# Conditioning prologue in `prepare`: modulation rows turned on chip instead of through DRAM, with loads and engine work reordered

A Trainium2 kernel in raw Bass, reviewed for correctness before it was run.

## The reference

~~~python
import numpy as np
import jax
import jax.numpy as jnp
def _softmax(x, axis=-1):
    return jax.nn.softmax(x, axis=axis)
def _gelu(x):
    return jax.nn.gelu(x, approximate=True)
def _silu(x):
    return jax.nn.silu(x)
def _sigmoid(x):
    return jax.nn.sigmoid(x)
def _layernorm(x, axis=-1, eps=1e-05):
    m = jnp.mean(x, axis=axis, keepdims=True)
    v = jnp.var(x, axis=axis, keepdims=True)
    return (x - m) / jnp.sqrt(v + eps)
def _scatter_add(tgt, idx, src, axis=0):
    return tgt.at[idx].add(src)
def _segment_sum(src, seg, n):
    return jax.ops.segment_sum(src, seg, n)
kernel_name = 'mk_adaln_d1_jaxref_r4_15fa87'
def setup_inputs(seed: int=0):
    np.random.seed(seed)
    _w = jnp.asarray
    def _L0_attn_setup():
        import jax, jax.numpy as jnp
        import numpy as np
        import math
        B, L, D, H = (32, 128, 1024, 32)
        HD = D // H
        key = jax.random.key(seed)
        ks = jax.random.split(key, 9)
        s = 1.0 / math.sqrt(D)
        return {'x': jax.random.normal(ks[0], (B, L, D), jnp.float32), 'Wq': jax.random.normal(ks[1], (D, D), jnp.float32) * s, 'bq': jax.random.normal(ks[2], (D,), jnp.float32) * s, 'Wk': jax.random.normal(ks[3], (D, D), jnp.float32) * s, 'bk': jax.random.normal(ks[4], (D,), jnp.float32) * s, 'Wv': jax.random.normal(ks[5], (D, D), jnp.float32) * s, 'bv': jax.random.normal(ks[6], (D,), jnp.float32) * s, 'Wo': jax.random.normal(ks[7], (D, D), jnp.float32) * s, 'bo': jax.random.normal(ks[8], (D,), jnp.float32) * s}
    _L0_attn_in = _L0_attn_setup()
    def _L0_ffn_setup():
        import jax, jax.numpy as jnp
        import numpy as np
        LORA_SCALE = 16.0 / jnp.sqrt(16.0)
        TOP_K = 2
        key = jax.random.key(seed)
        k1, k2, k3, k4 = jax.random.split(key, 4)
        B_, S, D, O, E, R = (4, 512, 1024, 1024, 4, 16)
        x = jax.random.normal(k1, (B_, S, D), dtype=jnp.float32)
        router_w = jax.random.normal(k2, (E, D), dtype=jnp.float32) * 0.02
        A = jax.random.normal(k3, (E, R, D), dtype=jnp.float32) * 0.02
        B = jax.random.normal(k4, (O,), dtype=jnp.float32)
        B = jax.random.normal(k4, (E, O, R), dtype=jnp.float32) * 0.02
        return {'x': x, 'router_w': router_w, 'A': A, 'B': B}
    _L0_ffn_in = _L0_ffn_setup()
    _L0_c = _w((lambda *s: np.random.randn(*s).astype(np.float32) * 0.05)(4, 1024))
    _L0_wmod = _w((lambda *s: np.random.randn(*s).astype(np.float32) * 0.05)(1024, 6 * 1024) * 1024 ** (-0.5))
    _d = {'L0_attn_x': _L0_attn_in['x'], 'L0_attn_Wq': _L0_attn_in['Wq'], 'L0_attn_bq': _L0_attn_in['bq'], 'L0_attn_Wk': _L0_attn_in['Wk'], 'L0_attn_bk': _L0_attn_in['bk'], 'L0_attn_Wv': _L0_attn_in['Wv'], 'L0_attn_bv': _L0_attn_in['bv'], 'L0_attn_Wo': _L0_attn_in['Wo'], 'L0_attn_bo': _L0_attn_in['bo'], 'L0_ffn_router_w': _L0_ffn_in['router_w'], 'L0_ffn_A': _L0_ffn_in['A'], 'L0_ffn_B': _L0_ffn_in['B'], 'L0_c': _L0_c, 'L0_wmod': _L0_wmod}
    _x0 = _d['L0_attn_x']
    _d['L0_attn_x'] = jax.random.normal(jax.random.fold_in(jax.random.key(seed), 1), (4, 1024, 1024), dtype=_x0.dtype)
    del _x0
    return _d
def reference(L0_attn_x, L0_attn_Wq, L0_attn_bq, L0_attn_Wk, L0_attn_bk, L0_attn_Wv, L0_attn_bv, L0_attn_Wo, L0_attn_bo, L0_ffn_router_w, L0_ffn_A, L0_ffn_B, L0_c, L0_wmod):
    def _L0_attn_ref(x, Wq, bq, Wk, bk, Wv, bv, Wo, bo):
        import jax, jax.numpy as jnp
        import numpy as np
        import math
        B, L, D, H = (32, 128, 1024, 32)
        HD = D // H
        b, l, d = x.shape
        h, hd = (H, HD)
        q = (x @ Wq.T + bq).reshape(b, l, h, hd).transpose(0, 2, 1, 3)
        k = (x @ Wk.T + bk).reshape(b, l, h, hd).transpose(0, 2, 1, 3)
        v = (x @ Wv.T + bv).reshape(b, l, h, hd).transpose(0, 2, 1, 3)
        scores = jnp.einsum('bhqd,bhkd->bhqk', q, k) / math.sqrt(hd)
        causal = jnp.tril(jnp.ones((l, l), bool))
        scores = jnp.where(causal, scores, -jnp.inf)
        att = jax.nn.softmax(scores, axis=-1)
        out = jnp.einsum('bhqk,bhkd->bhqd', att, v)
        out = out.transpose(0, 2, 1, 3).reshape(b, l, d)
        return out @ Wo.T + bo
    def _L0_ffn_ref(x, router_w, A, B):
        import jax, jax.numpy as jnp
        import numpy as np
        LORA_SCALE = 16.0 / jnp.sqrt(16.0)
        TOP_K = 2
        D = x.shape[-1]
        flat = x.reshape(-1, D)
        logits = flat @ router_w.T
        topk_vals, topk_idx = jax.lax.top_k(logits, TOP_K)
        sparse = jnp.full_like(logits, -jnp.inf)
        rows = jnp.arange(logits.shape[0])[:, None]
        sparse = sparse.at[rows, topk_idx].set(topk_vals)
        gates = jax.nn.softmax(sparse, axis=-1)
        mid = jnp.einsum('tf,erf->ter', flat, A)
        all_deltas = jnp.einsum('ter,eor->teo', mid, B) * LORA_SCALE
        delta = jnp.einsum('te,teo->to', gates, all_deltas)
        return delta.reshape(*x.shape[:-1], -1)
    x = L0_attn_x
    mod = (_silu(L0_c) @ L0_wmod).reshape(L0_c.shape[0], 6, 1, -1)
    sa, ca, ga, sb, cb, gb = (mod[:, 0], mod[:, 1], mod[:, 2], mod[:, 3], mod[:, 4], mod[:, 5])
    ga = (2 * (ga >= 0) - 1) * jnp.maximum(jnp.abs(ga), 0.25)
    gb = (2 * (gb >= 0) - 1) * jnp.maximum(jnp.abs(gb), 0.25)
    h = _layernorm(x, axis=-1) * (1 + ca) + sa
    x = x + ga * _L0_attn_ref(h, L0_attn_Wq, L0_attn_bq, L0_attn_Wk, L0_attn_bk, L0_attn_Wv, L0_attn_bv, L0_attn_Wo, L0_attn_bo)
    h = _layernorm(x, axis=-1) * (1 + cb) + sb
    x = x + gb * _L0_ffn_ref(h, L0_ffn_router_w, L0_ffn_A, L0_ffn_B)
    return x
_drawn_inputs = setup_inputs
def setup_inputs(seed=0):
    import zlib
    import numpy as np
    out = dict(_drawn_inputs(seed))
    spreads = {}
    factors = {'L0_attn_bq': 61.738, 'L0_attn_bk': 64.0, 'L0_attn_bv': 6.779, 'L0_attn_bo': 7.477}
    for name, (base, spread) in spreads.items():
        noise = np.random.default_rng([zlib.crc32(name.encode()), seed]).standard_normal(out[name].shape)
        drawn = base * np.exp(spread * noise) if base else spread * noise
        out[name] = jnp.asarray(drawn.astype(out[name].dtype))
    for name, factor in factors.items():
        out[name] = (out[name] * factor).astype(out[name].dtype)
    return out
~~~

## The kernel before

This version passed the check below.

Parts that the change does not touch are left out, as marked.

~~~python
from contextlib import ExitStack
from itertools import zip_longest
import numpy as np
import concourse.bass as bass
from concourse import mybir
F32 = mybir.dt.float32
F32R = mybir.dt.float32r
BF16 = mybir.dt.bfloat16
ALU = mybir.AluOpType
ACT = mybir.ActivationFunctionType
AX = mybir.AxisListType
P = 128
BANK = 512
HEADS = 32
EPS = 1e-5
LORA_SCALE = 4.0
MASKED = -3.0e38
def wait_apart(eng, sem, value, tally):
    eng.wait_ge(sem, value)
    eng.sem_inc(tally, 1)
class Chain:
    def __init__(self, eng, sem, tally, base=0):
# ... lines 23 to 42 left out
def adaln_block(nc, x, Wq, bq, Wk, bk, Wv, bv, Wo, bo, router_w, lora_a, lora_b, c, wmod, out):
    NB, L, D = x.shape
    KT = D // P
    TT = L // P
    HD = D // HEADS
    HG = P // HD
    E, R, _ = lora_a.shape
    ER = E * R
    NR = ER + E
    QC = L // BANK
    NG = NB * KT
    SCALE = float(HD) ** -0.5
    QK_ROWS = 3 * HD
    SHIFT_ROW = QK_ROWS
    assert HD == 32 and L == 1024 and D == 1024
    gate_rows = nc.dram_tensor("gate_rows", [NB, 2, D], F32).ap()
    mod_rows = nc.dram_tensor("mod_rows", [NB, 6 * D], F32).ap()
    w_cols = nc.dram_tensor("w_cols", [3, KT, P, D], F32).ap()
    qk_split = nc.dram_tensor("qk_split", [NG, 4, P, L], F32).ap()
    v_tok = nc.dram_tensor("v_tok", [NG, P, TT, P], F32).ap()
    att_raw = nc.dram_tensor("att_raw", [NB, KT, P, L], F32).ap()
    att_sum = nc.dram_tensor("att_sum", [NB, KT, HG, L], F32).ap()
    att_inv = nc.dram_tensor("att_inv", [NB, KT, HG, L], F32).ap()
    with ExitStack() as top:
        def keep(name, shape, dt=F32):
            return top.enter_context(nc.sbuf_tensor(name, shape, dt))
        ident = keep("ident", [P, P])
        bias_col = keep("bias_col", [P, 3 * KT])
        mod1_col = keep("mod1_col", [P, NB * 2 * KT])
        silu_c = keep("silu_c", [P, KT, NB])
        down_t = keep("down_t", [P, KT, NR])
        up_t = keep("up_t", [2 * ER, D])
        tally = top.enter_context(nc.semaphore("tally"))
        with ExitStack() as early:
            def hold(name, shape, dt=F32):
                return early.enter_context(nc.sbuf_tensor(name, shape, dt))
            CT = BANK // P
# ... lines 80 to 88 left out
            x_loaded = [early.enter_context(nc.semaphore(f"x_loaded{i}")) for i in range(QC)]
# ... lines 90 to 93 left out
            with ExitStack() as weights:
                w_nat, w_raw = (weights.enter_context(nc.sbuf_tensor(n, [P, 3, KT * P], F32)) for n in ("w_nat", "w_raw4"))
                w_raw = w_raw[:].rearrange("p m (k n) -> p m k n", k=KT)
                weights_at = -(-nc.sbuf_base // 32) * 32
                w_hi, w_lo = (weights.enter_context(nc.sbuf_tensor(n, [P, 3, KT, P], F32R)) for n in ("w_hi2", "w_lo2"))
# ... lines 99 to 101 left out
        finish(nc, locals())
def prepare(nc, s):
    tally = s["tally"]
    (NB, D, KT, NR, ER, E, R, ident, bias_col, mod1_col, silu_c, down_t, up_t, mod_rows) = (
        s[n] for n in "NB D KT NR ER E R ident bias_col mod1_col silu_c down_t up_t mod_rows".split())
    (xn, x_loaded, w_nat, w_raw, w_hi, w_lo, row_mask, mask_b, ident_b, QC, TT) = (
        s[n] for n in "xn x_loaded w_nat w_raw w_hi w_lo row_mask mask_b ident_b QC TT".split())
    HALF = TT // QC
    weights = [s[n] for n in ("Wv", "Wq", "Wk")]
    MC = 2 * D // BANK
    CB = NB * KT
    MR = 2 * KT * NB
    with ExitStack() as ctx:
        def sb(name, shape, dt=F32):
            return ctx.enter_context(nc.sbuf_tensor(name, shape, dt))
        def sem(name):
            return ctx.enter_context(nc.semaphore(name))
        c_in = sb("c_in", [CB, P])
        bias_in = sb("bias_in", [3 * KT, P])
        down_in = sb("down_in", [NR, D])
        up_in = sb("up_in", [P, KT, 2, ER])
        mod1_in = sb("mod1_in", [MR, P])
        silu_e = sb("silu_e", [P, CB])
        silu_r = sb("silu_r", [P, CB])
        wm = sb("wm", [P, KT, MC * BANK])
        rows = sb("rows", [P, BANK])
        ps_small = ctx.enter_context(nc.psum_tensor("ps_small", [P, BANK], F32))
        ps_mod = ctx.enter_context(nc.psum_tensor("ps_mod", [P, BANK], F32))
        ps_w0 = [ctx.enter_context(nc.psum_tensor(f"ps_w0{i}", [P, KT, P], F32)) for i in range(2)]
        x_stats = sb("x_stats", [P, HALF, 2, 6])
        x_mv = sb("x_mv", [P, HALF, 2])
        x_rstd = sb("x_rstd", [P, HALF])
        minus_half = sb("minus_half0", [P, HALF])
        nat_loaded, w_turned, w_copied, w_hi_done = sem("nat_loaded0"), sem("w_turned0"), sem("w_copied0"), sem("w_hi_done0")
        x_chain, var_ready, rstd_ready, const_set = sem("x_chain"), sem("var_ready0"), sem("rstd_ready0"), sem("const_set0")
        ident_ready = sem("ident_ready")
        small_loaded, mod_loaded = sem("small_loaded"), sem("mod_loaded")
        small_done, small_copied = sem("small_done"), sem("small_copied")
        silu_exp, silu_ready, dve_chain = sem("silu_exp"), sem("silu_ready"), sem("dve_chain")
        wm_loaded = [sem(f"wm_loaded{k}") for k in range(KT)]
        mod_done, rows_ready, rows_stored = sem("mod_done"), sem("rows_ready"), sem("rows_stored")
        block = ctx.enter_context(nc.Block())
        wm_view = s["wmod"].rearrange("(k p) n -> p k n", p=P)
        @block.sync
        def _(sp):
            sp.dma_start(c_in[:], s["c"].rearrange("b (k p) -> (b k) p", p=P)).then_inc(small_loaded, 16)
            for i, b in enumerate((s["bq"], s["bk"], s["bv"])):
                sp.dma_start(bias_in[i * KT:(i + 1) * KT, :], b.rearrange("(g p) -> g p", p=P)).then_inc(small_loaded, 16)
            sp.dma_start(down_in[0:ER, :], s["lora_a"].rearrange("e r d -> (e r) d")).then_inc(small_loaded, 16)
            sp.dma_start(down_in[ER:NR, :], s["router_w"]).then_inc(small_loaded, 16)
            lb = s["lora_b"].rearrange("e (t p) r -> e p t r", p=P)
            for e in range(E):
                for copy in range(2):
                    sp.dma_start(up_in[:, :, copy, e * R:(e + 1) * R], lb[e]).then_inc(small_loaded, 16)
            for k in range(KT):
                sp.dma_start(wm[:, k], wm_view[:, k, 0:2 * D]).then_inc(wm_loaded[k], 16)
            s["load_x"](sp, 0, [0])
            for m in range(3):
                sp.dma_start(w_nat[:, m], weights[m].rearrange("(g p) n -> g p n", p=P)[0]).then_inc(nat_loaded, 16)
            s["load_x"](sp, 0, [1])
            sp.wait_ge(rows_ready, MC)
            for j in range(0, MC, 2):
                sp.dma_start(mod_rows[:, j * BANK:(j + 1) * BANK], rows[32 * j:32 * j + NB]).then_inc(rows_stored, 16)
            sp.wait_ge(rows_stored, 16 * MC)
            for b in range(0, NB, 2):
                sp.dma_start(mod1_in[b * 2 * KT:(b + 1) * 2 * KT, :], mod_rows[b, 0:2 * D].rearrange("(r p) -> r p", p=P)).then_inc(mod_loaded, 16)
        @block.gpsimd
        def _(pool):
            nc.gpsimd.memset(ident[:], 0.0).then_inc(ident_ready, 1)
            pool.wait_ge(ident_ready, 1)
            nc.gpsimd.affine_select(out=ident[:], in_=ident[:], compare_op=ALU.not_equal, fill=1.0, base=0,
                                    pattern=[[-1, P]], channel_multiplier=1).then_inc(ident_ready, 1)
            pool.wait_ge(ident_ready, 2)
            nc.gpsimd.tensor_copy(ident_b[:], ident[:]).then_inc(const_set, 1)
            nc.gpsimd.memset(mask_b[:], 0.0).then_inc(const_set, 1)
            nc.gpsimd.memset(row_mask[:], 0.0).then_inc(const_set, 1)
            nc.gpsimd.memset(minus_half[:], -0.5).then_inc(const_set, 1)
            pool.wait_ge(const_set, 4)
            last_block = row_mask[:, BANK - P:BANK]
            for mask in (mask_b[:], last_block):
                nc.gpsimd.affine_select(out=mask, in_=mask, compare_op=ALU.is_ge, fill=MASKED, base=0,
                                        pattern=[[-1, P]], channel_multiplier=1).then_inc(const_set, 1)
            pool.wait_ge(var_ready, HALF)
            nc.gpsimd.tensor_tensor(x_rstd[:], x_mv[:, :, 1], minus_half[:], ALU.pow).then_inc(rstd_ready, 1)
            for m in range(2):
                pool.wait_ge(w_hi_done, m + 1)
                nc.gpsimd.tensor_tensor(w_lo[:, m], w_raw[:, m], w_hi[:, m].bitcast(F32), ALU.subtract).then_inc(const_set, 1)
        @block.tensor
        def _(pe):
            pe.wait_ge(ident_ready, 2)
            pe.wait_ge(small_loaded, 16 * (6 + 2 * E))
            nc.tensor.transpose(ps_small[:, 0:CB], c_in[:], ident[0:CB, 0:CB])
            nc.tensor.transpose(ps_small[:, P:P + 3 * KT], bias_in[:], ident[0:3 * KT, 0:3 * KT]).then_inc(small_done, 1)
            pe.wait_ge(silu_ready, 1)
            for k in range(KT):
                pe.wait_ge(small_copied, k + 1)
                nc.tensor.transpose(ps_small[:, 0:NR], down_in[:, k * P:(k + 1) * P], ident[0:NR, 0:NR])
                nc.tensor.transpose(ps_small[:, P:2 * P], up_in[:, k].rearrange("p c r -> p (c r)"), ident[:]).then_inc(small_done, 1)
            for k in range(KT):
                pe.wait_ge(wm_loaded[k], 16)
                for j in range(MC):
                    last = nc.tensor.matmul(ps_mod[32 * j:32 * j + NB], silu_c[:, k], wm[:, k, j * BANK:(j + 1) * BANK],
                                            start=k == 0, stop=k == KT - 1)
            last.then_inc(mod_done, 1)
            def turn_w(m):
                pe.wait_ge(nat_loaded, 16 * 3)
                if m > 1:
                    pe.wait_ge(w_copied, m - 1)
                for k in range(KT):
                    last = nc.tensor.transpose(ps_w0[m % 2][:, k], w_nat[:, m, k * P:(k + 1) * P], ident[:])
                last.then_inc(w_turned, 1)
            turn_w(0)
            turn_w(1)
            pe.wait_ge(mod_loaded, 16 * NB)
            pe.wait_ge(small_copied, KT + 1)
            nc.tensor.transpose(ps_small[:, 0:MR], mod1_in[:], ident[0:MR, 0:MR]).then_inc(small_done, 1)
            turn_w(2)
        @block.scalar
        def _(act):
            act.wait_ge(small_done, 1)
            nc.scalar.activation(silu_e[:], ps_small[:, 0:CB], ACT.Exp, scale=-1.0).then_inc(silu_exp, 1)
            act.wait_ge(rows_ready, MC)
            for j in range(1, MC, 2):
                act.dma_start(mod_rows[:, j * BANK:(j + 1) * BANK], rows[32 * j:32 * j + NB]).then_inc(rows_stored, 16)
            for m in range(3):
                act.wait_ge(w_turned, m + 1)
                nc.scalar.activation(w_raw[:, m], ps_w0[m % 2][:], ACT.Copy).then_inc(w_copied, 1)
                act.wait_ge(w_copied, m + 1)
                nc.scalar.activation(w_hi[:, m], w_raw[:, m], ACT.Copy).then_inc(w_hi_done, 1)
                if m == 0:
                    act.wait_ge(rows_stored, 16 * MC)
                    for b in range(1, NB, 2):
                        act.dma_start(mod1_in[b * 2 * KT:(b + 1) * 2 * KT, :], mod_rows[b, 0:2 * D].rearrange("(r p) -> r p", p=P)).then_inc(mod_loaded, 16)
        @block.vector
        def _(dve):
            chain = Chain(dve, dve_chain, tally)
            dve.wait_ge(silu_exp, 1)
            chain.link(nc.vector.tensor_scalar_add(silu_e[:], silu_e[:], 1.0))
            chain.link(nc.vector.reciprocal(silu_r[:], silu_e[:]))
            nc.vector.tensor_tensor(silu_c[:].rearrange("p k b -> p b k"), ps_small[:, 0:CB].rearrange("p (b k) -> p b k", b=NB),
                                    silu_r[:].rearrange("p (b k) -> p b k", b=NB), ALU.mult).then_inc(silu_ready, 1)
            chain.link(nc.vector.tensor_copy(bias_col[:], ps_small[:, P:P + 3 * KT]))
            dve.sem_inc(small_copied, 1)
            for k in range(KT):
                dve.wait_ge(small_done, k + 2)
                chain.link(nc.vector.tensor_copy(down_t[:, k], ps_small[:, 0:NR]))
                nc.vector.tensor_copy(up_t[:, k * P:(k + 1) * P], ps_small[:, P:2 * P]).then_inc(small_copied, 1)
            dve.wait_ge(mod_done, 1)
            for j in range(MC):
                part = slice(32 * j, 32 * j + NB)
                nc.vector.tensor_copy(rows[part], ps_mod[part]).then_inc(rows_ready, 1)
            dve.wait_ge(x_loaded[0], 16)
            for t in range(HALF):
                for i in range(2):
                    nc.vector.bn_stats(x_stats[:, t, i], xn[:, t, i * (D // 2):(i + 1) * (D // 2)]).then_inc(x_chain, 1)
            dve.wait_ge(x_chain, 2 * HALF)
            for t in range(HALF):
                nc.vector.bn_aggr(x_mv[:, t], x_stats[:, t].rearrange("p a b -> p (a b)")).then_inc(x_chain, 1)
            dve.wait_ge(x_chain, 3 * HALF)
            nc.vector.tensor_scalar_add(x_mv[:, :, 1], x_mv[:, :, 1], EPS).then_inc(var_ready, HALF)
            dve.wait_ge(rstd_ready, 1)
            for t in range(HALF):
                nc.vector.tensor_scalar(xn[:, t], xn[:, t], x_mv[:, t, 0:1], x_rstd[:, t:t + 1], ALU.subtract, ALU.mult)
            dve.wait_ge(small_done, KT + 2)
            src = ps_small[:, 0:MR].rearrange("p (b v k) -> p b v k", b=NB, v=2)
            col = mod1_col[:].rearrange("p (b v k) -> p b v k", b=NB, v=2)
            chain.link(nc.vector.tensor_copy(col[:, :, 0], src[:, :, 0]))
            chain.link(nc.vector.tensor_scalar_add(col[:, :, 1], src[:, :, 1], 1.0))
def project(nc, s):
    tally = s["tally"]
    (xn, slot_q, slot_k, x_loaded, load_x, NB, L, D, HD, KT, TT, HG, QC, NG, QK_ROWS, SHIFT_ROW, ident, bias_col, mod1_col, silu_c, mod_rows, w_cols, qk_split, v_tok) = (
        s[n] for n in "xn slot_q slot_k x_loaded load_x NB L D HD KT TT HG QC NG QK_ROWS SHIFT_ROW ident bias_col mod1_col silu_c mod_rows w_cols qk_split v_tok".split())
    (w_nat, w_raw, w_hi, w_lo, row_mask, mask_b, ident_b, max_low, part_high, max_high, shift) = (
        s[n] for n in "w_nat w_raw w_hi w_lo row_mask mask_b ident_b max_low part_high max_high shift".split())
    NH = KT * QC
    HALF = TT // QC
    CT = BANK // P
    LAST = NB - 1
    ORDER = (2, 0, 1)
    UNITS = [(m, ch) for ch in range(QC) for m in range(3)]
    NU = len(UNITS)
    TURN_AHEAD = {2: (0, 1), 3: (2, 3, 4), 4: (5, 6, 7)}
    SPLIT_AHEAD = {3: (0, 1, 2, 3, 4), 4: (5, 6, 7)}
    TURN_REST = {0: (8, 9, 10), 1: (11, 12, 13), 2: (14, 15)}
    TURN_FIRST = {1: (8, 9, 10), 2: (11, 12, 13, 14, 15)}
    def tiles(n, u, ahead):
# ... lines 288 to 299 left out
    FIRST_ROW = NG - (KT - 2)
# ... lines 301 to 305 left out
    with ExitStack() as ctx:
        def sb(name, shape, dt=F32):
            return ctx.enter_context(nc.sbuf_tensor(name, shape, dt))
        def sem(name):
            return ctx.enter_context(nc.semaphore(name))
# ... lines 311 to 318 left out
        LINE = 512
# ... lines 320 to 327 left out
        v_out = sb("v_out", [P, TT, P])
        wm = sb("wm2", [P, KT, BANK])
        rows = sb("rows2", [P, KT, P])
        ps_h = [ctx.enter_context(nc.psum_tensor(f"ps_h{i}", [P, BANK], F32)) for i in range(2)]
        ps_u = [ctx.enter_context(nc.psum_tensor(f"ps_u{i}", [P, BANK], F32)) for i in range(2)]
        ps_v = [ctx.enter_context(nc.psum_tensor(f"ps_v{i}", [P, BANK], F32)) for i in range(QC)]
        ps_w = ctx.enter_context(nc.psum_tensor("ps_w", [P, KT, P], F32))
        weights = [s[("Wq", "Wk", "Wv")[w]] for w in ORDER]
        SEG = BANK // P
# ... lines 337 to 346 left out
        w_turned, w_copied = sem("w_turned"), sem("w_copied")
        wm_loaded, mod_done, rows_ready, rows_stored = sem("wm_loaded2"), sem("mod_done2"), sem("rows_ready2"), sem("rows_stored2")
        w_hi_done, w_lo_done = sem("w_hi_done2"), sem("w_lo_done2")
        unit_done, unit_free, hi_done = sem("unit_done"), sem("unit_free"), sem("hi_done")
# ... lines 351 to 372 left out
        def load_mod(sp, g):
            src = s["wmod"].rearrange("(k p) n -> p k n", p=P)[:, :, MOD0:].rearrange("p k (g n) -> g p k n", n=BANK)
            sp.dma_start(wm[:], src[g]).then_inc(wm_loaded, 16)
        @block.sync
        def _(sp):
# ... lines 378 to 382 left out
            def load_slot():
                for at, part in ((0, 0), (1, 1), (2, 0)):
                    sp.dma_start(slot_q[at * HD:(at + 1) * HD].bitcast(F32), qk_split[0, part].rearrange("(h d) n -> d h n", d=HD)).then_inc(slot_loaded, 16)
                for at, part in ((0, 2), (1, 2), (2, 3)):
                    sp.dma_start(slot_k[at * HD:(at + 1) * HD].bitcast(F32), qk_split[0, part].rearrange("(h d) n -> d h n", d=HD)).then_inc(slot_loaded, 16)
            for m in range(3):
                load_natural(sp, m, 1)
                keep(sp, m, 0)
            for n in range(NG):
# ... lines 392 to 416 left out
                if b == LAST and g + 1 < KT:
                    sp.wait_ge(mod_done, g + 1)
                    load_mod(sp, g + 1)
                store(n, 1)
# ... lines 421 to 424 left out
            for h in range(HG):
                sp.dma_start(slot_q[SHIFT_ROW:SHIFT_ROW + 1, h, BANK:2 * BANK].bitcast(F32), shift[1][h * CT:(h + 1) * CT, :].bitcast(F32)).then_inc(shift_loaded, 16)
            sp.wait_ge(rows_ready, SEG * KT)
            for j in range(SEG):
                dst = mod_rows[:, MOD0:].rearrange("b (g j n) -> j b g n", j=SEG, n=P)[j]
                sp.dma_start(dst, rows[32 * j:32 * j + NB]).then_inc(rows_stored, 16)
            sp.wait_ge(rows_stored, 16 * SEG)
            sp.wait_ge(shift_loaded, 16 * HG)
            sp.wait_ge(wm_loaded, 16 * KT)
            sp.wait_ge(v_stored, 16 * NG)
            sp.wait_ge(q_stored, 32 * NG)
# ... lines 436 to 440 left out
        def _(pool):
# ... lines 442 to 447 left out
            def split_lo(b, i):
                half, k = divmod(i, KT)
                pool.wait_ge(h_hi_done, NH * b + i + 1)
                cols = slice(half * BANK, (half + 1) * BANK)
                nc.gpsimd.tensor_tensor(h_lo[:, k, cols], h_full[:, (NH * b + i) % 3], h_hi[:, k, cols].bitcast(F32), ALU.subtract).then_inc(h_lo_done, 1)
            nc.gpsimd.memset(minus_half[:], -0.5).then_inc(const_set, 1)
# ... lines 454 to 478 left out
        def _(act):
# ... lines 480 to 488 left out
            def copy_v(n, ch):
                act.wait_ge(v_turned, QC * n + ch + 1)
                if ch == 0 and n > 0:
                    act.wait_ge(v_stored, 16 * n)
                nc.scalar.activation(v_out[:, ch * HALF:(ch + 1) * HALF], ps_v[ch][:].rearrange("p (t n) -> p t n", n=P), ACT.Copy).then_inc(v_copied, 1)
            def copy_w(n, m):
                if n > 1:
                    act.wait_ge(w_lo_done, 3 * (n - 2) + m + 1)
                act.wait_ge(w_kept[m], 16 * n)
                act.wait_ge(w_turned, 3 * (n - 1) + m + 1)
                nc.scalar.activation(w_raw[:, m], ps_w[:], ACT.Copy).then_inc(w_copied, 1)
            def weights_hi(n, m):
                if n < KT:
# ... lines 502 to 505 left out
                act.wait_ge(unit_done, units_upto(n - 1, m, QC - 1))
                nc.scalar.activation(w_hi[:, m], w_raw[:, m], ACT.Copy).then_inc(w_hi_done, 1)
            def split_h(b, i):
                half, k = divmod(i, KT)
                if b > 0 and k == 0:
                    act.wait_ge(unit_done, units_upto(KT * b - 1, 2, half))
                act.wait_ge(h_full_done, NH * b + i + 1)
                nc.scalar.activation(h_hi[:, k, half * BANK:(half + 1) * BANK], h_full[:, (NH * b + i) % 3], ACT.Copy).then_inc(h_hi_done, 1)
            for i in range(KT):
                split_h(0, i)
# ... lines 516 to 529 left out
        def _(dve):
            def layernorm(tile, t):
                chain = Chain(dve, dve_chain, tally, (tile - TT) * 3)
                src = xn[:, t]
                dve.wait_ge(x_loaded[t // HALF], 16 * (tile // TT + 1))
                for i in range(2):
                    last = nc.vector.bn_stats(stats[:, i], src[:, i * (D // 2):(i + 1) * (D // 2)])
                    chain.link(last)
                chain.link(nc.vector.bn_aggr(mean_var[:], stats[:].rearrange("p a b -> p (a b)")))
                nc.vector.tensor_scalar_add(mean_var[:, 1:2], mean_var[:, 1:2], EPS).then_inc(var_ready, 1)
                dve.wait_ge(rstd_ready, tile - TT + 1)
                nc.vector.tensor_scalar(src, src, mean_var[:, 0:1], rstd[:], ALU.subtract, ALU.mult).then_inc(xn_ready, 1)
            def modulate(b, i):
                k = i % KT
# ... lines 544 to 549 left out
            def evict(n, u):
# ... lines 551 to 558 left out
                else:
                    dve.wait_ge(hi_done, halves_upto(n, m, ch))
                    part = slice(ch * BANK, (ch + 1) * BANK)
                    nc.vector.scalar_tensor_tensor(qk_lo[:, m - 1, part], ps_u[u % 2][:], bias, qk_hi[:, m - 1, part].bitcast(F32),
                                                   ALU.add, ALU.subtract).then_inc(unit_free, 1)
            def max_row(use):
                _, i, ch, hs = use
                width = min(BANK, (i + 1) * P - ch * BANK)
                bank = ps_h[place[use] % 2]
                part = slice(hs[0], hs[-1] + 1)
                if i < CT:
                    dst = max_low[:].rearrange("p (h i) -> p h i", i=CT)[:, part, i]
                else:
                    dst = part_high[:].rearrange("p (h i) c -> p h i c", i=CT)[:, part, i - CT, ch]
                if len(hs) == 2:
                    dve.wait_ge(row_done, place[use] + 1)
# ... lines 575 to 605 left out
            for n in range(NG):
                b, g = divmod(n, KT)
                for u in range(NU):
                    if u == 3 and b == LAST:
                        wait_apart(dve, mod_done, g + 1, tally)
                        for j in range(SEG):
                            part = slice(32 * j, 32 * j + NB)
                            nc.vector.tensor_copy(rows[part, g], ps_w[part, 0]).then_inc(rows_ready, 1)
                    for at in tiles(n, u, TURN_AHEAD):
                        modulate(*at)
# ... lines 616 to 627 left out
        def _(pe):
            def turn_w(n, m):
                pe.wait_ge(nat_loaded[m], 16 * n)
                if n > 1 or m > 0:
                    pe.wait_ge(w_copied, 3 * (n - 1) + m)
                for k in range(KT):
                    last = nc.tensor.transpose(ps_w[:, k], w_nat[:, m, k * P:(k + 1) * P], ident[:])
                last.then_inc(w_turned, 1)
            def turn_h(b, i):
# ... lines 637 to 641 left out
                for t in range(HALF):
                    last = nc.tensor.transpose(ps_h[i % 2][:, t * P:(t + 1) * P], xn[:, half * HALF + t, k * P:(k + 1) * P], ident[:])
                last.then_inc(h_turned, 1)
            def unit(n, u, between):
# ... lines 646 to 653 left out
                if NU * n + u > 1:
                    pe.wait_ge(unit_free, NU * n + u - 1)
                tok = slice(ch * BANK, (ch + 1) * BANK)
                for k in range(KT):
                    if NU * n + u == 0:
# ... lines 659 to 666 left out
            def turn_v(n, ch):
# ... lines 668 to 670 left out
                for t in range(BANK // P):
                    last = nc.tensor.transpose(ps_v[ch][:, t * P:(t + 1) * P], v_feat[:, ch, t * P:(t + 1) * P], ident[:])
                last.then_inc(v_turned, 1)
            def more_mod(g):
                pe.wait_ge(wm_loaded, 16 * (g + 1))
                if g > 0:
                    wait_apart(pe, rows_ready, SEG * g, tally)
                for k in range(KT):
                    for j in range(SEG):
                        last = nc.tensor.matmul(ps_w[32 * j:32 * j + NB, 0], silu_c[:, k], wm[:, k, j * P:(j + 1) * P],
                                                start=k == 0, stop=k == KT - 1)
                last.then_inc(mod_done, 1)
            def row(use):
                _, i, ch, hs = use
# ... lines 685 to 698 left out
            def turn_max(use):
                pe.wait_ge(max_ready, 1)
                pe.wait_ge(row_free, place[use] - 1)
                nc.tensor.transpose(ps_h[place[use] % 2][0:HG * CT, 0:P], max_high[:], ident[:]).then_inc(row_done, 1)
            for i in range(KT):
                turn_h(0, i)
            for n in range(NG):
                b, g = divmod(n, KT)
                for u in range(NU):
# ... lines 708 to 710 left out
                    if u > 2 and n + 1 < KT:
                        turn_w(n + 1, u - 3)
                    if u == 2 and b == LAST:
                        more_mod(g)
# ... lines 715 to 719 left out
def attend(nc, s):
    tally = s["tally"]
    (L, KT, TT, HD, HG, QC, NG, SCALE, QK_ROWS, SHIFT_ROW, ident, qk_split, v_tok, att_raw, att_sum) = (
        s[n] for n in "L KT TT HD HG QC NG SCALE QK_ROWS SHIFT_ROW ident qk_split v_tok att_raw att_sum".split())
    (slot_q, slot_k, row_mask, mask_b, ident_b, max_low, part_high, max_high, shift) = (
        s[n] for n in "slot_q slot_k row_mask mask_b ident_b max_low part_high max_high shift".split())
    SLOTS = 3
    CT = BANK // P
    steps = [(ch, j) for ch in reversed(range(QC)) for j in range((ch + 1) * CT)]
    NSTEP = len(steps)
    PAIRS = NSTEP // 2
    LONG = (QC * CT)
    PBUF = 8
    RB = 3
    ADDS = LONG - 3
    LOW_ADDS = CT - 1
    LOW_AT = (1, 3, 5)
    HOPS = 2
    MASKS = QC * CT
    FIRST = LONG - CT
    assert QC == 2 and steps[LONG][1] == 0 and steps[FIRST][1] == CT
    high, low, EARLY = row_plan(TT, CT, QC, HG)
    LAG = 3
    SHARE = (2, 1, 2, 1, 1)
    FIRST_SHARE = ((1, 1, 1, 1, 1), (0,) * 5) + ((2, 2, 2, 2, 2),) * (PAIRS - 2)
# ... lines 745 to 774 left out
    with ExitStack() as ctx:
        def sb(name, shape, dt=F32):
            return ctx.enter_context(nc.sbuf_tensor(name, shape, dt))
        def sem(name):
            return ctx.enter_context(nc.semaphore(name))
# ... lines 780 to 788 left out
        ps_s = [ctx.enter_context(nc.psum_tensor(f"ps_s{i}", [P, 2, BANK], F32)) for i in range(2)]
        ps_r = [ctx.enter_context(nc.psum_tensor(f"ps_r{i}", [P, BANK], F32)) for i in range(RB)]
        ps_o = ctx.enter_context(nc.psum_tensor("ps_o", [P, BANK], F32))
# ... lines 792 to 816 left out
        def load(eng, t):
            slot, done = t % SLOTS, qkv_loaded[t % SLOTS]
            for at, part in ((0, 0), (1, 1), (2, 0)):
                eng.dma_start(q_st[slot][at * HD:(at + 1) * HD].bitcast(F32), qk_split[t, part].rearrange("(h d) n -> d h n", d=HD)).then_inc(done, 16)
            for at, part in ((0, 2), (1, 2), (2, 3)):
                eng.dma_start(k_st[slot][at * HD:(at + 1) * HD].bitcast(F32), qk_split[t, part].rearrange("(h d) n -> d h n", d=HD)).then_inc(done, 16)
            load_v(eng, t)
        @block.sync
# ... lines 825 to 899 left out
        def _(act):
            def copy_o(t, ch):
                act.wait_ge(o_done, 2 * t + 2 - ch)
                if t > 0:
                    act.wait_ge(att_stored[ch], 16 * t)
                nc.scalar.activation(att[:, ch], ps_o[:], ACT.Copy).then_inc(o_copied, 1)
            def copy_sums(t, ch):
                act.wait_ge(sum_done, sums_upto["sum", t, ch])
                if t > 0:
                    act.wait_ge(sums_stored[ch], 16 * t)
                nc.scalar.activation(sums[:, ch], bank_of(("sum", t, ch))[:], ACT.Copy).then_inc(sum_copied, 1)
            def exponents(t, k):
                off = offset(k)
# ... lines 913 to 942 left out
        def _(dve):
            def max_row(use):
# ... lines 945 to 947 left out
                if len(hs) == 2:
                    part = slice(hs[0], hs[0] + 2)
                    dst = max_low[:].rearrange("p (h i) -> p h i", i=CT)[:, part, i] if i < CT else part_high[:].rearrange("p (h i) c -> p h i c", i=CT)[:, part, i - CT, ch]
                    dve.wait_ge(row_done, rows_upto[use])
                    nc.vector.reduce_max(dst, bank[:].rearrange("p (a n) -> p a n", a=2)[:, :, 0:width], AX.X).then_inc(row_free, 1)
# ... lines 953 to 974 left out
            def add_low(t, i):
# ... lines 976 to 981 left out
                dve.wait_ge(masked, masked_upto(t, k))
                cols = slice(offset(k), BANK)
                so_far = prob[:, buffer_of(t, LONG), :, cols] if i == 0 else low_total[:, :, cols]
                nc.vector.tensor_tensor(low_total[:, :, cols], so_far, prob[:, buffer_of(t, k), :, cols], ALU.add).then_inc(low_added, 1)
# ... lines 986 to 1001 left out
        def _(pe):
# ... lines 1003 to 1024 left out
            def turn_max(use):
# ... lines 1026 to 1030 left out
                bank_free(use)
                nc.tensor.transpose(bank_of(use)[0:HG * CT, 0:P], (max_high if ch == 1 else max_low)[:], ident[:]).then_inc(row_done, 1)
            def pass_1(items):
                for use in items:
# ... lines 1035 to 1047 left out
            def weigh(t, k):
# ... lines 1049 to 1060 left out
                for h in range(HG):
                    part = slice(h * HD, (h + 1) * HD)
                    last = nc.tensor.matmul(ps_o[part, off:], v_sb[t % SLOTS][:, j, part], prob[:, buffer_of(t, k), h, off:], start=j == 0, stop=end)
                last.then_inc(weighed, 1)
# ... lines 1065 to 1122 left out
def finish(nc, s):
# ... lines 1124 to 1126 left out
    T = 2
    CW = T * P
    CPB = L // CW
    NC = NB * CPB
    HV = D // BANK
    UN = T * HV
    KP = BANK // CW
    TG = KT // KP
    TB = TG - 1
    RES = 3
    assert 2 * ER == P
    with ExitStack() as ctx:
        def sb(name, shape, dt=F32):
            return ctx.enter_context(nc.sbuf_tensor(name, shape, dt))
        def sem(name):
            return ctx.enter_context(nc.semaphore(name))
# ... lines 1143 to 1181 left out
        ps_y2 = ctx.enter_context(nc.psum_tensor("ps_y", [P, 2, BANK], F32))
        ps_t = [ctx.enter_context(nc.psum_tensor(f"ps_t{i}", [P, BANK], F32)) for i in range(TB)]
        ps_l = ctx.enter_context(nc.psum_tensor("ps_l", [P, BANK], F32))
        ps_d2 = ctx.enter_context(nc.psum_tensor("ps_d", [P, 2, BANK], F32))
# ... lines 1186 to 1215 left out
        def _(sp):
            def load_raw(n):
                sp.dma_start(at_raw[:], att_raw[batch_of(n)].rearrange("g p n -> p g n")[:, :, columns(n)]).then_inc(at_loaded, 16)
            def load_inv(n):
                for h in range(HG):
                    src = att_inv[batch_of(n), :, h, columns(n)].unsqueeze(0).to_broadcast([HD, KT, CW])
                    sp.dma_start(at_inv[h * HD:(h + 1) * HD], src).then_inc(at_loaded, 16)
            def load_at(n):
                load_raw(n)
                load_inv(n)
            def load_res(n):
                src = x[batch_of(n), columns(n), :].rearrange("(t p) d -> p t d", p=P)
                sp.dma_start(res[n % RES][:], src).then_inc(res_loaded[n % RES], 16)
            def load_gates(b):
                sp.dma_start(gates_bc[:, b % 2], gate_rows[b, 0:1].to_broadcast([P, D])).then_inc(gates_loaded, 16)
# ... lines 1231 to 1248 left out
            for b in range(NB):
                rows = slice(b * 2 * KT, (b + 1) * 2 * KT)
                sp.dma_start(mod2_in[rows, :], mod_rows[b, 3 * D:5 * D].rearrange("(r p) -> r p", p=P)).then_inc(mod_loaded, 16)
                for i, v in enumerate((2, 5)):
                    rows = slice((b * 2 + i) * KT, (b * 2 + i + 1) * KT)
                    sp.dma_start(gate_in[rows, :], mod_rows[b, v * D:(v + 1) * D].rearrange("(r p) -> r p", p=P)).then_inc(gate_loaded, 16)
            for b in range(1, NB):
                sp.dma_start(inv[:, b], by_partition(att_sum, b)).then_inc(sums_loaded, 16)
# ... lines 1257 to 1349 left out
        def _(dve):
# ... lines 1351 to 1439 left out
            col = mod2_col[:].rearrange("p (b v k) -> p b v k", b=NB, v=2)
            nc.vector.tensor_copy(col[:, :, 0], src[:, :, 0]).then_inc(mod_ready, 1)
            nc.vector.tensor_scalar_add(col[:, :, 1], src[:, :, 1], 1.0).then_inc(mod_ready, 1)
            dve.wait_ge(bc_loaded, 16)
            dve.wait_ge(const_ready, 3)
# ... lines 1445 to 1478 left out
        def _(pe):
# ... lines 1480 to 1531 left out
            project(0, 0)
            pe.wait_ge(mod_loaded, 16 * NB)
            nc.tensor.transpose(ps_l[:, 0:2 * KT * NB], mod2_in[:], ident[0:2 * KT * NB, 0:2 * KT * NB]).then_inc(mod_turned, 1)
            for u in range(1, UN):
                project(0, u)
# ... lines 1537 to 1553 left out
_INS = ["L0_attn_x", "L0_attn_Wq", "L0_attn_bq", "L0_attn_Wk", "L0_attn_bk", "L0_attn_Wv", "L0_attn_bv", "L0_attn_Wo",
        "L0_attn_bo", "L0_ffn_router_w", "L0_ffn_A", "L0_ffn_B", "L0_c", "L0_wmod"]
def kernel(**inputs):
# ... lines 1557 to 1560 left out
    for name in _INS:
        a = np.ascontiguousarray(inputs[name])
        arrays[f"in_{name}"] = a
        args.append(nc.dram_tensor(f"in_{name}", a.shape, mybir.dt.from_np(a.dtype), kind="ExternalInput").ap())
    out = nc.dram_tensor("out_x", arrays["in_L0_attn_x"].shape, F32, kind="ExternalOutput").ap()
# ... lines 1566 to 1569 left out
~~~

## The change

The change removes the DRAM round trip that turned the first two modulation vectors (shift and scale of the first layernorm) into per-feature columns. The four row groups left in `ps_mod` are copied to `rows` by VectorE and ScalarE together, and TensorE transposes them straight into `ps_small` in 4-column pieces. The weight-tile loads and transposes move ahead of the large `wmod` load and its matmuls, so the first weight split and the first layernorm no longer wait behind them.

~~~diff
--- before.py
+++ after.py
@@ -119,9 +119,8 @@
         c_in = sb("c_in", [CB, P])
         bias_in = sb("bias_in", [3 * KT, P])
         down_in = sb("down_in", [NR, D])
         up_in = sb("up_in", [P, KT, 2, ER])
-        mod1_in = sb("mod1_in", [MR, P])
         silu_e = sb("silu_e", [P, CB])
         silu_r = sb("silu_r", [P, CB])
         wm = sb("wm", [P, KT, MC * BANK])
         rows = sb("rows", [P, BANK])
@@ -134,13 +133,13 @@
         minus_half = sb("minus_half0", [P, HALF])
         nat_loaded, w_turned, w_copied, w_hi_done = sem("nat_loaded0"), sem("w_turned0"), sem("w_copied0"), sem("w_hi_done0")
         x_chain, var_ready, rstd_ready, const_set = sem("x_chain"), sem("var_ready0"), sem("rstd_ready0"), sem("const_set0")
         ident_ready = sem("ident_ready")
-        small_loaded, mod_loaded = sem("small_loaded"), sem("mod_loaded")
+        small_loaded = sem("small_loaded")
         small_done, small_copied = sem("small_done"), sem("small_copied")
         silu_exp, silu_ready, dve_chain = sem("silu_exp"), sem("silu_ready"), sem("dve_chain")
         wm_loaded = [sem(f"wm_loaded{k}") for k in range(KT)]
-        mod_done, rows_ready, rows_stored = sem("mod_done"), sem("rows_ready"), sem("rows_stored")
+        mod_done, rows_ready = sem("mod_done"), [sem(f"rows_ready{i}") for i in range(2)]
         block = ctx.enter_context(nc.Block())
         wm_view = s["wmod"].rearrange("(k p) n -> p k n", p=P)
         @block.sync
         def _(sp):
@@ -152,20 +151,14 @@
             lb = s["lora_b"].rearrange("e (t p) r -> e p t r", p=P)
             for e in range(E):
                 for copy in range(2):
                     sp.dma_start(up_in[:, :, copy, e * R:(e + 1) * R], lb[e]).then_inc(small_loaded, 16)
-            for k in range(KT):
-                sp.dma_start(wm[:, k], wm_view[:, k, 0:2 * D]).then_inc(wm_loaded[k], 16)
             s["load_x"](sp, 0, [0])
             for m in range(3):
                 sp.dma_start(w_nat[:, m], weights[m].rearrange("(g p) n -> g p n", p=P)[0]).then_inc(nat_loaded, 16)
+            for k in range(KT):
+                sp.dma_start(wm[:, k], wm_view[:, k, 0:2 * D]).then_inc(wm_loaded[k], 16)
             s["load_x"](sp, 0, [1])
-            sp.wait_ge(rows_ready, MC)
-            for j in range(0, MC, 2):
-                sp.dma_start(mod_rows[:, j * BANK:(j + 1) * BANK], rows[32 * j:32 * j + NB]).then_inc(rows_stored, 16)
-            sp.wait_ge(rows_stored, 16 * MC)
-            for b in range(0, NB, 2):
-                sp.dma_start(mod1_in[b * 2 * KT:(b + 1) * 2 * KT, :], mod_rows[b, 0:2 * D].rearrange("(r p) -> r p", p=P)).then_inc(mod_loaded, 16)
         @block.gpsimd
         def _(pool):
             nc.gpsimd.memset(ident[:], 0.0).then_inc(ident_ready, 1)
             pool.wait_ge(ident_ready, 1)
@@ -196,14 +189,8 @@
             for k in range(KT):
                 pe.wait_ge(small_copied, k + 1)
                 nc.tensor.transpose(ps_small[:, 0:NR], down_in[:, k * P:(k + 1) * P], ident[0:NR, 0:NR])
                 nc.tensor.transpose(ps_small[:, P:2 * P], up_in[:, k].rearrange("p c r -> p (c r)"), ident[:]).then_inc(small_done, 1)
-            for k in range(KT):
-                pe.wait_ge(wm_loaded[k], 16)
-                for j in range(MC):
-                    last = nc.tensor.matmul(ps_mod[32 * j:32 * j + NB], silu_c[:, k], wm[:, k, j * BANK:(j + 1) * BANK],
-                                            start=k == 0, stop=k == KT - 1)
-            last.then_inc(mod_done, 1)
             def turn_w(m):
                 pe.wait_ge(nat_loaded, 16 * 3)
                 if m > 1:
                     pe.wait_ge(w_copied, m - 1)
@@ -211,28 +198,36 @@
                     last = nc.tensor.transpose(ps_w0[m % 2][:, k], w_nat[:, m, k * P:(k + 1) * P], ident[:])
                 last.then_inc(w_turned, 1)
             turn_w(0)
             turn_w(1)
-            pe.wait_ge(mod_loaded, 16 * NB)
+            turn_w(2)
+            for k in range(KT):
+                pe.wait_ge(wm_loaded[k], 16)
+                for j in range(MC):
+                    last = nc.tensor.matmul(ps_mod[32 * j:32 * j + NB], silu_c[:, k], wm[:, k, j * BANK:(j + 1) * BANK],
+                                            start=k == 0, stop=k == KT - 1)
+            last.then_inc(mod_done, 1)
             pe.wait_ge(small_copied, KT + 1)
-            nc.tensor.transpose(ps_small[:, 0:MR], mod1_in[:], ident[0:MR, 0:MR]).then_inc(small_done, 1)
-            turn_w(2)
+            for j in range(MC):
+                pe.wait_ge(rows_ready[j % 2], j // 2 + 1)
+                part = slice(32 * j, 32 * j + NB)
+                for i in range(BANK // P):
+                    r = j * (BANK // P) + i
+                    last = nc.tensor.transpose(ps_small[:, r * NB:(r + 1) * NB], rows[part, i * P:(i + 1) * P], ident[part, part])
+            last.then_inc(small_done, 1)
         @block.scalar
         def _(act):
             act.wait_ge(small_done, 1)
             nc.scalar.activation(silu_e[:], ps_small[:, 0:CB], ACT.Exp, scale=-1.0).then_inc(silu_exp, 1)
-            act.wait_ge(rows_ready, MC)
-            for j in range(1, MC, 2):
-                act.dma_start(mod_rows[:, j * BANK:(j + 1) * BANK], rows[32 * j:32 * j + NB]).then_inc(rows_stored, 16)
             for m in range(3):
                 act.wait_ge(w_turned, m + 1)
                 nc.scalar.activation(w_raw[:, m], ps_w0[m % 2][:], ACT.Copy).then_inc(w_copied, 1)
                 act.wait_ge(w_copied, m + 1)
                 nc.scalar.activation(w_hi[:, m], w_raw[:, m], ACT.Copy).then_inc(w_hi_done, 1)
-                if m == 0:
-                    act.wait_ge(rows_stored, 16 * MC)
-                    for b in range(1, NB, 2):
-                        act.dma_start(mod1_in[b * 2 * KT:(b + 1) * 2 * KT, :], mod_rows[b, 0:2 * D].rearrange("(r p) -> r p", p=P)).then_inc(mod_loaded, 16)
+            act.wait_ge(mod_done, 1)
+            for j in range(1, MC, 2):
+                part = slice(32 * j, 32 * j + NB)
+                nc.scalar.activation(rows[part], ps_mod[part], ACT.Copy).then_inc(rows_ready[1], 1)
         @block.vector
         def _(dve):
             chain = Chain(dve, dve_chain, tally)
             dve.wait_ge(silu_exp, 1)
@@ -245,12 +240,8 @@
             for k in range(KT):
                 dve.wait_ge(small_done, k + 2)
                 chain.link(nc.vector.tensor_copy(down_t[:, k], ps_small[:, 0:NR]))
                 nc.vector.tensor_copy(up_t[:, k * P:(k + 1) * P], ps_small[:, P:2 * P]).then_inc(small_copied, 1)
-            dve.wait_ge(mod_done, 1)
-            for j in range(MC):
-                part = slice(32 * j, 32 * j + NB)
-                nc.vector.tensor_copy(rows[part], ps_mod[part]).then_inc(rows_ready, 1)
             dve.wait_ge(x_loaded[0], 16)
             for t in range(HALF):
                 for i in range(2):
                     nc.vector.bn_stats(x_stats[:, t, i], xn[:, t, i * (D // 2):(i + 1) * (D // 2)]).then_inc(x_chain, 1)
@@ -261,10 +252,14 @@
             nc.vector.tensor_scalar_add(x_mv[:, :, 1], x_mv[:, :, 1], EPS).then_inc(var_ready, HALF)
             dve.wait_ge(rstd_ready, 1)
             for t in range(HALF):
                 nc.vector.tensor_scalar(xn[:, t], xn[:, t], x_mv[:, t, 0:1], x_rstd[:, t:t + 1], ALU.subtract, ALU.mult)
+            dve.wait_ge(mod_done, 1)
+            for j in range(0, MC, 2):
+                part = slice(32 * j, 32 * j + NB)
+                nc.vector.tensor_copy(rows[part], ps_mod[part]).then_inc(rows_ready[0], 1)
             dve.wait_ge(small_done, KT + 2)
-            src = ps_small[:, 0:MR].rearrange("p (b v k) -> p b v k", b=NB, v=2)
+            src = ps_small[:, 0:MR].rearrange("p (v k b) -> p b v k", b=NB, v=2)
             col = mod1_col[:].rearrange("p (b v k) -> p b v k", b=NB, v=2)
             chain.link(nc.vector.tensor_copy(col[:, :, 0], src[:, :, 0]))
             chain.link(nc.vector.tensor_scalar_add(col[:, :, 1], src[:, :, 1], 1.0))
 def project(nc, s):
~~~

## The check

The check is the build for the chip, then a run in the instruction-level simulator with its race detector on. The run must end, and the outputs must be finite and agree with the reference within bounds. The ways it can end:

A. it passes
B. a data race: two accesses to the same memory (SBUF, PSUM or DRAM) that nothing orders, a PSUM bank conflict among them
C. a semaphore race: a wait that different increments can meet, or an increment or clear that is not ordered with a wait and can change what the wait sees
D. deadlock or hang: instructions wait on each other for ever, whether the build finds the cycle, the simulator stops, or the run times out
E. NaN or inf turns up in an output or on the way
F. wrong values: finite, but they differ from the reference by more than the check allows
G. a read of memory that was never written or still holds another tile's data, or an access out of bounds
H. the build refuses the kernel: no space, an operand or instruction that the hardware rules do not allow, or a check of the builder such as low-precision accumulation
I. the chip stops the program with an error

## The review, before the run

Constants used: NB=4, KT=8, MC=4, MR=64, CB=32, HALF=4.

**Layout of the new transposes.** Group j at partition 32j holds features 512j to 512j+511, for four batches. Piece i gives `r = j * (BANK // P) + i`, so feature = 128r + p, with r = 8v + k. It lands in columns 4r to 4r+3, one per batch. That is `(v k b)`, which the new `rearrange("p (v k b) -> p b v k")` reads. The pieces fill columns 0–63, exactly MR. `ident[part, part]` is a 4×4 identity on the same partitions as the data. All 512 columns of each `rows[part]` are written first, and unwritten partitions of `rows` are never named.

**`rows` and its semaphores.** VectorE writes groups 0 and 2 and increments `rows_ready[0]`. ScalarE writes groups 1 and 3 and increments `rows_ready[1]`. PE waits (0,1), (1,1), (0,2), (1,2) for j=0..3. Each semaphore has one in-order producer, so no wait can be met by the wrong engine's increment.

**`ps_mod`.** Both readers wait on `mod_done`, carried by the last matmul. PE does not write the bank again. VectorE reads quadrants 0 and 2 while ScalarE may read quadrants 1 and 3 of the same bank. The Trainium skill's PSUM page makes a collision a matter of bank × quadrant, so this is legal. A detector that went by whole banks would object.

**`ps_small`.** PE overwrites it only after `pe.wait_ge(small_copied, KT + 1)`. That is one `sem_inc` plus eight copies = 9. `small_done` totals 1 + 8 + 1 = 10, matching `dve.wait_ge(small_done, KT + 2)`. No other engine touches the bank while the 16 transposes run.

**Place of least trust: row tiles of the 16 transposes.** Operands start at partitions 0, 32, 64 and 96, so four row tiles write one bank on all quadrants. The `rows_ready` waits order the data. They do not make group j's last transpose finish before group j+1's first. The Trainium skill's PSUM page says overlapping writes from different row tiles into one bank × quadrant collide on silicon. The outputs are disjoint columns from one engine's instruction stream, so an access-based detector should see no conflict. A detector that models row tiles would report B. A start of 96 with K=4 fits the 32-row tile positions of the skill's TensorE page. The old code already used 96 as an output start, but no visible line used it as a matmul input start, so some H risk remains.

**Deadlock.** PE runs `turn_w(0..2)` before the mod matmuls. `turn_w(2)` needs `w_copied` ≥ 1, and ScalarE supplies that from `w_turned` ≥ 1 alone. ScalarE waits on `mod_done` only after its three weight copies. VectorE waits on `mod_done` only after the layernorm, which depends on Pool's `rstd_ready` and not on PE's weight transposes or mod matmuls. Pool needs two `w_hi_done`. There is no cycle.

**`ps_w0`.** `turn_w(2)` reuses bank pair 0 behind `w_copied` ≥ 1, as before. The PSUM total is 1+1+2+2 = 6 banks.

**DMAs.** `small_loaded` reaches 16·14, `nat_loaded` 16·3 and each `wm_loaded[k]` 16. All are waited for in full. The second half of `x` still crosses the block's end on `x_loaded[1]`, as it did in the passing version; `xn` and that semaphore outlive `prepare`.

**Dropped DRAM data.** `mod_rows[:, 0:2D]` is no longer written. The visible later readers in `finish` take 2D–3D, 3D–5D and 5D–6D, and `project` writes eight 512-column groups from `MOD0`. A `MOD0` of 2D fits 6144 − 4096, although its definition is not shown. No use of `mod1_in`, `mod_loaded` or `rows_stored` survives in `prepare`.

**Numerics.** Copies and fp32 transposes by identity move the same values as before. No precision is lost.

Chances: A 73%, B 9%, C 2%, D 3%, E 1%, F 3%, G 2%, H 6%, I 1%.

Forecast: A.

## The result

The version failed with a data race.

~~~text
PsumBankConflict: PSUM bank conflict (core 0): PE WRITE(ps_small) and the earlier PE WRITE(ps_small) both use PSUM bank 0, partitions 0-31, and nothing orders them: the earlier instruction is PE instruction #78 and engine PE is only synchronized with PE instructions through #74. PSUM collision: two Tensor Engine matmuls from different row tiles (stationary operands at SBUF partitions 0 and 32, tiling mode 32x128) write the same PSUM bank quadrant (partitions 0-127 and 0-127) without ordering. The PE array runs different row tiles of one tiling mode concurrently; on trn2 this is NRT error 1004 (PSUM_COLLISION) at 4 or more fp32 columns per matmul and silently wrong sums at 1-2 columns. Order the two with a semaphore wait, or put them on different banks. (neuron-cc's scheduler fences such pairs, in a pass concourse does not run; Tile serializes the accesses to each PSUM bank.)
Prior Instruction I-210 :  PE Matmult out=[dt.float32@ps_small_set+12:[[512, 128], [1, 4]]] in=[dt.float32@ident_set:[[128, 4], [1, 4]], dt.float32@rows_set+384:[[512, 4], [1, 128]]] start_tensor_calc=True stop_tensor_calc=True is_transpose=True tile_size=(32, 128) tile_position=(0, 0) 
Current Instruction I-212 :  PE Matmult wait:S[rows_ready1]>=1 out=[dt.float32@ps_small_set+16:[[512, 128], [1, 4]]] in=[dt.float32@ident_set+4128:[[128, 4], [1, 4]], dt.float32@rows_set+16384:[[512, 4], [1, 128]]] start_tensor_calc=True stop_tensor_calc=True is_transpose=True tile_size=(32, 128) tile_position=(32, 0) 
~~~

## The repair

A later version passed the same check. Against the failing version:

~~~diff
--- before.py
+++ after.py
@@ -200,25 +200,24 @@
             turn_w(0)
             turn_w(1)
             turn_w(2)
             for k in range(KT):
                 pe.wait_ge(wm_loaded[k], 16)
                 for j in range(MC):
                     last = nc.tensor.matmul(ps_mod[32 * j:32 * j + NB], silu_c[:, k], wm[:, k, j * BANK:(j + 1) * BANK],
                                             start=k == 0, stop=k == KT - 1)
             last.then_inc(mod_done, 1)
-            pe.wait_ge(small_copied, KT + 1)
+            pe.wait_ge(w_copied, 3)
             for j in range(MC):
                 pe.wait_ge(rows_ready[j % 2], j // 2 + 1)
                 part = slice(32 * j, 32 * j + NB)
                 for i in range(BANK // P):
-                    r = j * (BANK // P) + i
-                    last = nc.tensor.transpose(ps_small[:, r * NB:(r + 1) * NB], rows[part, i * P:(i + 1) * P], ident[part, part])
+                    last = nc.tensor.transpose(ps_w0[j // 2][:, (j % 2) * KT // 2, i * NB:(i + 1) * NB], rows[part, i * P:(i + 1) * P], ident[part, part])
             last.then_inc(small_done, 1)
         @block.scalar
         def _(act):
             act.wait_ge(small_done, 1)
             nc.scalar.activation(silu_e[:], ps_small[:, 0:CB], ACT.Exp, scale=-1.0).then_inc(silu_exp, 1)
             for m in range(3):
                 act.wait_ge(w_turned, m + 1)
                 nc.scalar.activation(w_raw[:, m], ps_w0[m % 2][:], ACT.Copy).then_inc(w_copied, 1)
                 act.wait_ge(w_copied, m + 1)
@@ -252,22 +251,22 @@
             nc.vector.tensor_scalar_add(x_mv[:, :, 1], x_mv[:, :, 1], EPS).then_inc(var_ready, HALF)
             dve.wait_ge(rstd_ready, 1)
             for t in range(HALF):
                 nc.vector.tensor_scalar(xn[:, t], xn[:, t], x_mv[:, t, 0:1], x_rstd[:, t:t + 1], ALU.subtract, ALU.mult)
             dve.wait_ge(mod_done, 1)
             for j in range(0, MC, 2):
                 part = slice(32 * j, 32 * j + NB)
                 nc.vector.tensor_copy(rows[part], ps_mod[part]).then_inc(rows_ready[0], 1)
             dve.wait_ge(small_done, KT + 2)
-            src = ps_small[:, 0:MR].rearrange("p (v k b) -> p b v k", b=NB, v=2)
-            col = mod1_col[:].rearrange("p (b v k) -> p b v k", b=NB, v=2)
-            chain.link(nc.vector.tensor_copy(col[:, :, 0], src[:, :, 0]))
-            chain.link(nc.vector.tensor_scalar_add(col[:, :, 1], src[:, :, 1], 1.0))
+            src = [ps_w0[v][:, ::KT // 2, 0:NB * KT // 2].rearrange("p a (i b) -> p b a i", b=NB) for v in range(2)]
+            col = mod1_col[:].rearrange("p (b v a i) -> p b v a i", b=NB, v=2, a=2)
+            chain.link(nc.vector.tensor_copy(col[:, :, 0], src[0]))
+            chain.link(nc.vector.tensor_scalar_add(col[:, :, 1], src[1], 1.0))
 def project(nc, s):
     tally = s["tally"]
     (xn, slot_q, slot_k, x_loaded, load_x, NB, L, D, HD, KT, TT, HG, QC, NG, QK_ROWS, SHIFT_ROW, ident, bias_col, mod1_col, silu_c, mod_rows, w_cols, qk_split, v_tok) = (
         s[n] for n in "xn slot_q slot_k x_loaded load_x NB L D HD KT TT HG QC NG QK_ROWS SHIFT_ROW ident bias_col mod1_col silu_c mod_rows w_cols qk_split v_tok".split())
     (w_nat, w_raw, w_hi, w_lo, row_mask, mask_b, ident_b, max_low, part_high, max_high, shift) = (
         s[n] for n in "w_nat w_raw w_hi w_lo row_mask mask_b ident_b max_low part_high max_high shift".split())
     NH = KT * QC
     HALF = TT // QC
     CT = BANK // P
~~~

## Which parts matter

Each of these was run through the same check:

- only the part of the repair at lines 209 to 209 (from `pe.wait_ge(small_copied, KT + 1)`) of the failing version: failed with a data race, as before
- only the part of the repair at lines 214 to 215 (from `r = j * (BANK // P) + i`) of the failing version: failed with a data race ("PsumBankConflict: PSUM bank conflict (core 0): PE WRITE(ps_w00) and the earlier Activation READ(ps_w00) both use PSUM bank 2, partitions 0-31, and nothing orders them: the earlier instruction is Activation instruction #6 and engine PE is only synchronized with Activation instructions through #2. Two engines may not access one 2048-byte PSUM bank within the same 32-partition quadrant at the same time, reads included and whether or not their bytes overlap (here partitions 0-127 on Activation and 0-127 on PE): the bank is one single-ported RAM per partition")
- only the part of the repair at lines 261 to 264 (from `src = ps_small[:, 0:MR].rearrange("p (v k b) -> p b v k", b=NB, v=2)`) of the failing version: failed with a data race, as before
- the repair without its part at lines 209 to 209 (from `pe.wait_ge(small_copied, KT + 1)`) of the failing version: failed with a data race ("PsumBankConflict: PSUM bank conflict (core 0): PE WRITE(ps_w00) and the earlier Activation READ(ps_w00) both use PSUM bank 2, partitions 0-31, and nothing orders them: the earlier instruction is Activation instruction #6 and engine PE is only synchronized with Activation instructions through #2. Two engines may not access one 2048-byte PSUM bank within the same 32-partition quadrant at the same time, reads included and whether or not their bytes overlap (here partitions 0-127 on Activation and 0-127 on PE): the bank is one single-ported RAM per partition")
- the repair without its part at lines 214 to 215 (from `r = j * (BANK // P) + i`) of the failing version: failed with a data race, as before
- the repair without its part at lines 261 to 264 (from `src = ps_small[:, 0:MR].rearrange("p (v k b) -> p b v k", b=NB, v=2)`) of the failing version: passed the check

## Why

**The fault.** The lines are the inner transpose and its destination:

`last = nc.tensor.transpose(ps_small[:, r * NB:(r + 1) * NB], rows[part, i * P:(i + 1) * P], ident[part, part])`

Here `part = slice(32 * j, 32 * j + NB)`, so group j's operands start at SBUF partition 32j. With four rows, each transpose takes a 32-row tile of the array, which the message prints as `tile_size=(32, 128)`. The four groups therefore use four different row tiles. All sixteen outputs go to columns 0–63 of `ps_small`, which is one bank, over all 128 partitions.

**The pair reported.** The earlier write is `ps_small_set+12` with input `rows_set+384`. That is j=0, i=3, giving r=3 and column 12. The later write is `ps_small_set+16` with input `rows_set+16384` (32·512). That is j=1, i=0. Their tile positions are (0, 0) and (32, 0).

**Why nothing orders them.** Counting PE transposes and matmuls in code order gives 2 + 16 + 24 + 32 = 74 through the last modulation matmul. Instruction 74 is thus the one carrying `mod_done`, and j=0's four transposes are 75 to 78.

Before j=1, PE waits on `rows_ready[1]`. ScalarE raises it after waiting for `mod_done`, so the wait proves completion only through #74, as the tool says. The same gap exists at j=1→2 and j=2→3, though only the first was reported.

The earlier version had no such pair: it made a single transpose of `mod1_in`, which starts at partition 0.

**What the repair does.** Lines 214–215 remove the fault. Each `ps_w0` tensor is 8·128 fp32 wide, or two banks, and `(j % 2) * KT // 2` is 0 or 4. Groups 0 to 3 therefore land in four different banks, one row tile each. This is a cure: the shared bank is gone. The repair without these lines failed as before. With these lines alone, the row-tile report was replaced by a conflict between PE and ScalarE.

Line 209 is needed because of that move. ScalarE still reads `ps_w0[0]` in its m=2 copy, which is its sixth instruction: one exp, then copy and split for m=0 and m=1, then this copy. PE knew of ScalarE only through #2, from `turn_w(2)`'s wait for `w_copied` ≥ 1. Group 0's own wait is on VectorE. `pe.wait_ge(w_copied, 3)` closes the gap. Without it the repair fails, and alone it leaves the original race. The old `small_copied` wait has no further use here, because `ps_small` is no longer overwritten.

Lines 261–264 have nothing to do with the race. They move VectorE's reads to where the data now lies, with k = 4a + i.

**What the evidence does not settle.** The repair without lines 261–264 passed. By the code, VectorE would then read `ps_small[:, 0:MR]`, which still holds the last `down_in` transpose, so `mod1_col` would be wrong. The pass suggests that the bounds do not notice an error of that size, so it does not show those lines to be unnecessary. Nor does the full repair's pass prove the new column layout; that rests on reading the indices. Ordering the groups with a semaphore wait, as the message also offers, was not run.

## On a chip

Yes, it can do harm. The tool message and the Trainium skill's PSUM page both say that unordered writes from different row tiles of one tiling mode into one bank and quadrant raise `PSUM_COLLISION`, error 1004, at four or more fp32 columns per matmul, and each write here has four columns. No chip run of this kernel is shown, so whether each pair really overlaps in time is not shown.

## The review in hindsight

The review named the cause and chose another letter. Under "Place of least trust" it identified the four row tiles writing one bank, cited the rule, and saw that the `rows_ready` waits "do not make group j's last transpose finish before group j+1's first."

The step that went wrong followed: "The outputs are disjoint columns from one engine's instruction stream, so an access-based detector should see no conflict." It noted that a detector that models row tiles would report B, but rested its forecast on an unchecked assumption, that the detector compares bytes and takes one engine's stream as ordered. The rule just cited goes by bank × quadrant and does not ask for overlapping bytes, and it concerns two writes from TensorE itself. The review had already used bank × quadrant when judging `ps_mod`.

The code was enough to decide it. `rows[part, ...]` starts at 0, 32, 64 and 96, every destination is `ps_small[:, ...]`, and no PE wait between groups depends on the previous group's transposes. With the hazard established from the skill page and no line closing it, B deserved far more than 9%.

## What to carry to other kernels

When small matmuls or transposes take operands from different 32-partition starts, list the row tile and the PSUM bank of each output. Two row tiles of one tiling mode that write one bank and quadrant conflict, even on one engine and with disjoint columns, unless an ordering wait or an explicit drain stands between them; separate banks also cure it. When outputs move to another bank to fix this, count again who last read or wrote that bank: here the move alone raised a new conflict with ScalarE until a wait was added. A pass within output bounds does not prove that a small term is read from the right place.
